# A change to a kernel

A Trainium2 kernel in Tile. Each change is traced through the code before it is run; then its result is given, and at the end why.

## The inputs

From the reference program:

~~~python
kernel_name = 'mk_decoder_postln_d1_seqx_r4_0be323'
~~~

The reference program's inputs, by name, type and shape:

~~~text
x: float32 [16, 256, 256]
ctx_1024: float32 [16, 256, 256]
L0_attn_A: float32 [256]
L0_attn_B: float32 [256, 256]
L0_attn_W: float32 [256, 256]
L0_attn_b: float32 [256]
L0_xattn_Wq: float32 [256, 256]
L0_xattn_bq: float32 [256]
L0_xattn_Wk: float32 [256, 256]
L0_xattn_bk: float32 [256]
L0_xattn_Wv: float32 [256, 256]
L0_xattn_bv: float32 [256]
L0_xattn_Wo: float32 [256, 256]
L0_xattn_bo: float32 [256]
L0_ffn_router_w1: float32 [256, 128]
L0_ffn_router_w2: float32 [128, 16]
L0_ffn_w1: float32 [16, 256, 512]
L0_ffn_w2: float32 [16, 256, 512]
L0_ffn_w3: float32 [16, 512, 256]
~~~

## The kernel

This version passes the check below. Parts that the changes do not touch are left out, as marked.

~~~python
from contextlib import ExitStack
import concourse.bass as bass
import concourse.tile as tile
from concourse import mybir
from concourse.masks import make_identity
from concourse._compat import with_exitstack
F32 = mybir.dt.float32
F32R = mybir.dt.float32r
I32 = mybir.dt.int32
U32 = mybir.dt.uint32
AF = mybir.ActivationFunctionType
ALU = mybir.AluOpType
AX = mybir.AxisListType
PSUM = bass.MemoryType.PSUM
DRAM = bass.MemoryType.DRAM
P = 128
B, S, D = 16, 256, 256
H, DK = 16, 16
WINDOW = 50
E, DFF, RH = 16, 512, 128
CAP = 64
HALF = P // E
PAIRS = B // 2
EPS = 1e-5
# ... lines 25 to 34 stand in the diff
    while live:
        for g in list(live):
            try:
                next(g)
            except StopIteration:
                live.remove(g)
def chain(*gens):
    for g in gens:
        yield from g
@with_exitstack
def decoder_layer(ctx: ExitStack, tc: tile.TileContext, a: dict, out: bass.AP):
    nc = tc.nc
    const = ctx.enter_context(tc.tile_pool(name="const", bufs=1))
    small = ctx.enter_context(tc.tile_pool(name="small", bufs=4))
    dram = ctx.enter_context(tc.tile_pool(name="dram", bufs=1, space=DRAM))
    keep = ctx.enter_context(tc.tile_pool(name="keep", bufs=1))
    ps_m = ctx.enter_context(tc.tile_pool(name="ps_m", bufs=2, space=PSUM))
# ... lines 52 to 57 stand in the diff
    ident = const.tile([P, P], F32, name="ident")
    make_identity(nc, ident)
    identr = const.tile([P, P], F32R, name="identr")
    dve.tensor_copy(identr, ident)
    neghalf = const.tile([P, 4], F32, name="neghalf")
    pool.memset(neghalf, -0.5)
    mask = const.tile([P, 164], F32, name="mask")
    pool.memset(mask, 0.0)
    for half in range(2):
        rows = mask[64 * half : 64 * half + 64]
        for sign in (1, -1):
            pool.affine_select(
                out=rows, in_=rows, pattern=[[sign, 164]], compare_op=ALU.is_ge,
# ... lines 71 to 76 stand in the diff
    idx_g = const.tile([P, E, PAIRS], I32, name="idx_g")
    wgt = const.tile([P, E, PAIRS], F32, name="wgt")
    x2d = [dram.tile([2 * S, D], F32, name=f"x2d_{j}") for j in range(PAIRS)]
    accd = [dram.tile([2 * S, D], F32, name=f"accd_{j}") for j in range(PAIRS)]
    def layernorm(dst, y, n, name, last=False):
        st = small.tile([P, n, 6], F32, tag="st", name=f"st_{name}")
        mv = small.tile([P, n, 2], F32, tag="mv", name=f"mv_{name}")
        for c in range(n):
            dve.bn_stats(st[:, c, :], y[:, c, :])
            dve.bn_aggr(mv[:, c, :], st[:, c, :])
        ve = small.tile([P, n], F32, tag="ve", name=f"ve_{name}")
        pool.tensor_scalar(ve, mv[:, :, 1], EPS, None, ALU.add)
        rstd = small.tile([P, n], F32, tag="rstd", name=f"rstd_{name}")
        pool.tensor_tensor(rstd, ve, neghalf[:, :n], ALU.pow)
        if last:
            shift = small.tile([P, n], F32, tag="shift", name=f"shift_{name}")
            dve.scalar_tensor_tensor(shift, mv[:, :, 0], -1.0, rstd, ALU.mult, ALU.mult)
        for c in range(n):
            if last:
                act.activation(
                    dst[:, c, :], y[:, c, :], AF.Identity, bias=shift[:, c : c + 1],
                    scale=rstd[:, c : c + 1],
                )
            else:
                dve.tensor_scalar(
                    dst[:, c, :], y[:, c, :], mv[:, c, 0:1], rstd[:, c : c + 1],
# ... lines 103 to 127 stand in the diff
        rope = wf.tile([P, 2, 2, DK], F32, name="rope")
        WoT = wa.tile([P, 2, 2, D], F32R, name="WoT")
# ... lines 130 to 152 stand in the diff
            for c in range(2):
                for n, src in enumerate((kS[b % 2], qS[b % 2])):
                    nc.tensor.transpose(
                        ps[:, n, c * P : (c + 1) * P],
                        src[:, c, 2 * i : 2 * i + 2].rearrange("p h t d -> p (h t d)"), identr,
# ... lines 158 to 274 stand in the diff
                for c in range(2):
                    nc.tensor.transpose(
# ... lines 277 to 282 stand in the diff
            for c in range(2):
                dve.bn_stats(st[:, c, :], y[:, c, :])
                dve.bn_aggr(mv[:, c, :], st[:, c, :])
            return mv
        def deviation(mv, name):
            ve = small.tile([P, 2], F32, tag="ve", name=f"ve_{name}")
            pool.tensor_scalar(ve, mv[:, :, 1], EPS, None, ALU.add)
            rstd = small.tile([P, 2], F32, tag="rstd", name=f"rstd_{name}")
            pool.tensor_tensor(rstd, ve, neghalf[:, :2], ALU.pow)
            return rstd
        def centred(dst, y, mv, rstd):
            for c in range(2):
                dve.tensor_scalar(
# ... lines 296 to 302 stand in the diff
            hf = DK // 2
            nv, t1v, t2v = (t.rearrange("p c (h d) -> p c h d", d=DK) for t in (n, t1, t2))
            cos = rope[:, :, 0, :].unsqueeze(2).to_broadcast([P, 2, H, DK])
            sin = rope[:, :, 1, :].unsqueeze(2).to_broadcast([P, 2, H, DK])
            eng.tensor_tensor(t1v, nv, cos, ALU.mult)
            yield
# ... lines 309 to 468 stand in the diff
            else:
# ... lines 470 to 476 stand in the diff
            idx = keep.tile([P, CAP], U32, tag="idx", name=f"idx_{half}")
            cur = lg
            for r in range(CAP // 8):
                at = slice(8 * r, 8 * r + 8)
                dve.max(out=top[:, at], in_=cur)
                dve.max_index(out=idx[:, at], in_max=top[:, at], in_values=cur)
                if r < CAP // 8 - 1:
                    rest = keep.tile([P, S], F32, tag="rest", name=f"rest_{half}_{r}", bufs=2)
                    dve.match_replace(
                        out=rest, in_to_replace=top[:, at], in_values=cur, imm_value=LOWEST
                    )
                    cur = rest
                step += 1
                yield step, LATE
            nm = small.tile([P, 1], F32, tag="rm", name=f"rm_{half}")
            dve.tensor_scalar(nm, top[:, 0:1], -1.0, None, ALU.mult)
            ex = keep.tile([P, S], F32, tag="rest", name=f"ex_{half}", bufs=2)
            total = small.tile([P, 1], F32, tag="rt", name=f"rt_{half}")
            act.activation(ex, lg, AF.Exp, bias=nm, accum_out=total)
            pt = keep.tile([P, CAP], F32, tag="pt", name=f"pt_{half}")
            act.activation(pt, top, AF.Exp, bias=nm)
            yield step + 1, LATE
            rt = small.tile([P, 1], F32, tag="rr", name=f"rr_{half}")
            dve.reciprocal(rt, total)
            dve.tensor_scalar(pt, pt, rt, None, ALU.mult)
            sm = small.tile([P, 1], F32, tag="rs", name=f"rs_{half}")
            dve.tensor_reduce(sm, pt, AX.X, ALU.add)
            dve.tensor_scalar(sm, sm, 1e-9, None, ALU.add)
            rs = small.tile([P, 1], F32, tag="ri", name=f"ri_{half}")
            dve.reciprocal(rs, sm)
            yield step + 2, LATE
            twice = keep.tile([P, 2, 2, CAP], F32, tag="twice", name=f"twice_{half}")
            for i in range(2):
                dve.tensor_copy(twice[:, 0, i, :], idx)
                dve.tensor_scalar(twice[:, 1, i, :], pt, rs, None, ALU.mult)
            js = slice(half * HALF // 2, (half + 1) * HALF // 2)
            for n, dst in ((0, idx_g), (1, wgt)):
                yield step + 3 + 2 * n, TENSOR
                ps = ps_m.tile([P, HALF // 2, 2, E], F32, tag="m", name=f"pi_{half}_{n}")
                nc.tensor.transpose(
                    ps.rearrange("p j i e -> p (j i e)"),
                    twice[:, n].rearrange("p i c -> p (i c)"), ident,
                )
                yield step + 4 + 2 * n, FIRST
                for i in range(2):
                    rows = slice(CAP * i, CAP * i + CAP)
                    dve.tensor_scalar(
                        dst[rows, :, js].rearrange("p e j -> p j e"), ps[rows, :, i, :],
# ... lines 525 to 591 stand in the diff
                self.gen, self.start = gen, start
                self.at = next(gen)
            def go(self, step, slot):
                while self.at == (step - self.start, slot):
                    now, self.at = self.at, next(self.gen, None)
                    if self.at is None:
# ... lines 598 to 609 stand in the diff
        def slot(step, n):
# ... lines 611 to 633 stand in the diff
    gat = ctx.enter_context(tc.tile_pool(name="gat", bufs=4))
    wpools = [ctx.enter_context(tc.tile_pool(name=f"experts{i}", bufs=1)) for i in range(3)]
    big = ctx.enter_context(tc.tile_pool(name="big", bufs=2))
    mid = ctx.enter_context(tc.tile_pool(name="mid", bufs=3))
    ps_g = ctx.enter_context(tc.tile_pool(name="ps_g", bufs=2, space=PSUM))
    ps_x = ctx.enter_context(tc.tile_pool(name="ps_x", bufs=2, space=PSUM))
    raw_of, matrices, gathered = {}, {}, {}
    def load_expert(e):
        if e >= E:
            return
        r1 = raws.tile([P, 2, DFF], F32, tag="r1", name=f"r1_{e}")
        r2 = raws.tile([P, 2, DFF], F32, tag="r2", name=f"r2_{e}")
        r3 = raws.tile([P, 4, D], F32, tag="r3", name=f"r3_{e}")
# ... lines 647 to 650 left out
    def split_expert(e):
        if e >= E:
            return
        ws = []
        for i, r in enumerate(raw_of.pop(e)):
            w = wpools[e % 3].tile([P, 2] + list(r.shape[1:]), F32R, tag=f"w{i}", name=f"w{i}_{e}")
            ws.append(w)
            for k in range(2):
                n = r.shape[1] // 2
                at = slice(k * n, (k + 1) * n)
                split(w[:, 0, at], w[:, 1, at], r[:, at], act, dve)
                yield
        matrices[e] = ws
        load_expert(e + 2)
    def gather(e, j0, nj):
        xT = big.tile([P, 2, 2, nj * P], F32R, tag="xT", name=f"xT_{e}_{j0}")
        for h in range(nj // 2):
            ps = ps_x.tile([P, 2, 2 * P], F32, tag="x", name=f"ptr_{e}_{j0}_{h}")
            for n in range(2):
                j = j0 + 2 * h + n
                xg = gat.tile([P, D], F32, tag="xg", name=f"xg_{e}_{j}")
                pool.indirect_dma_start(
                    out=xg, out_offset=None, in_=x2d[j][:, :],
                    in_offset=bass.IndirectOffsetOnAxis(ap=idx_g[:, e, j : j + 1], axis=0),
                )
                for k in range(2):
                    nc.tensor.transpose(
                        ps[:, k, n * P : (n + 1) * P], xg[:, k * P : (k + 1) * P], ident
                    )
            at = slice(2 * h * P, 2 * (h + 1) * P)
            split(xT[:, 0, :, at], xT[:, 1, :, at], ps)
            yield
        gathered[e, j0] = xT
    def outputs(e, j0, nj, w3, hT):
        for h in range(nj // 2):
            py = ps_m.tile([P, 2, D], F32, tag="m", name=f"py_{e}_{j0}_{h}")
            for n in range(2):
                at = (2 * h + n) * P
                i = 0
                for f in range(4):
                    for l, r in PASSES:
                        nc.tensor.matmul(
                            py[:, n, :], hT[:, l, f, at : at + P], w3[:, r, f, :],
# ... lines 694 to 696 left out
            for n in range(2):
                j = j0 + 2 * h + n
                y = mid.tile([P, D], F32, tag="y", name=f"y_{e}_{j}", bufs=4)
                act.activation(y, py[:, n, :], AF.Copy, scale=wgt[:, e, j : j + 1])
                pool.indirect_dma_start(
                    out=accd[j][:, :],
                    out_offset=bass.IndirectOffsetOnAxis(ap=idx_g[:, e, j : j + 1], axis=0),
                    in_=y, in_offset=None, compute_op=ALU.add,
# ... lines 705 to 708 left out
    waiting = []
    def hidden(e, j0, nj):
        xT = gathered.pop((e, j0))
        w1, w2, w3 = matrices[e]
        cols = nj * P
        hT = big.tile([P, 2, 4, cols], F32R, tag="hT", name=f"eh_{e}_{j0}")
        for f in range(4):
            pair = []
            for w, tag in ((w1, "g"), (w2, "u")):
                ps = ps_g.tile([P, cols], F32, tag=tag, name=f"p{tag}_{e}_{j0}_{f}")
                i = 0
                for k in range(2):
                    for l, r in PASSES:
                        nc.tensor.matmul(
                            ps, w[:, l, k, f * P : (f + 1) * P], xT[:, r, k, :],
# ... lines 724 to 726 left out
                pair.append(ps)
            gate = mid.tile([P, cols], F32, tag="gate", name=f"gate_{e}_{j0}_{f}")
            act.activation(gate, pair[0], AF.Silu)
            h = mid.tile([P, cols], F32, tag="h", name=f"h_{e}_{j0}_{f}")
            dve.tensor_tensor(h, gate, pair[1], ALU.mult)
            split(hT[:, 0, f, :], hT[:, 1, f, :], h)
            yield
            if f == 1 and waiting:
                yield from waiting.pop()
        waiting.append(outputs(e, j0, nj, w3, hT))
    def finish(j):
        x3 = mid.tile([P, 4, D], F32, tag="x3", name=f"x3_{j}", bufs=4)
# ... lines 739 to 750 left out
    for n, unit in enumerate(units):
        side = []
        if n + 1 < len(units):
            side.append(gather(*units[n + 1]))
# ... lines 755 to 768 left out
def kernel(**inputs):
# ... lines 770 to 772 left out
    def plain(name):
        return np.ascontiguousarray(inputs[name])
    def turned(name):
# ... lines 776 to 811 left out
~~~

## The check

Each version is built for the chip and then run in the instruction-level simulator with its race detector on. The run must end, and the outputs must be finite and agree with the reference within bounds. A version can fail by a data race, a semaphore race, a deadlock, NaN or inf, wrong values, a read of memory that it has not written, or a refusal by the build. The simulator fills memory that was never written with NaN and refuses most reads of bytes that still belong to an earlier tile. Tile gives a tile its slot at its first write; tiles of one tag take their slots in the order in which the code first writes them, while other ready work may be reordered; a deadlock over slots is found when the kernel is built.

## Change 1, to the kernel above

~~~diff
--- before.py
+++ after.py
@@ -25,10 +25,8 @@
 MASKED = -float(2 ** 30)
 LOWEST = -3.0e38
 HIGHEST = 3.0e38
-AHEAD = 3
+LAG = 6
 KEYS = ((0, 114), (14, 178), (78, 242), (142, 256))
-PCOL = (0, 128 + 14, 384 + 78, 640 + 14)
-PAD = 768
 PASSES = ((0, 0), (0, 1), (1, 0))
 def run(*gens):
     live = list(gens)
@@ -52,6 +50,8 @@
     act, dve, pool = nc.scalar, nc.vector, nc.gpsimd
     def copy(eng, dst, src):
         (eng.copy if eng is act else eng.tensor_copy)(dst, src)
+    def remainder(dst, src):
+        dve.tensor_tensor(dst[:, 1], src, dst[:, 0].bitcast(F32), ALU.subtract)
     def split(hi, lo, src, hi_eng=act, lo_eng=dve):
         copy(hi_eng, hi, src)
         lo_eng.tensor_tensor(lo, src, hi.bitcast(F32), ALU.subtract)
@@ -71,6 +71,7 @@
                 fill=MASKED, base=WINDOW - sign * 50, channel_multiplier=-sign,
             )
     masks = (mask[:, 50:164], mask[:, 0:164], mask[:, 0:164], mask[:, 0:114])
+    maskT = const.tile([P, 2, 192], F32R, name="maskT")
     second = const.tile([P, 1], F32, name="second")
     pool.memset(second[:CAP], 0.0)
     pool.memset(second[CAP:], float(S))
@@ -103,25 +104,24 @@
                     ALU.subtract, ALU.mult,
                 )
     with ExitStack() as actx:
-        io = actx.enter_context(tc.tile_pool(name="io", bufs=2))
-        scr = actx.enter_context(tc.tile_pool(name="scr", bufs=2))
+        io = actx.enter_context(tc.tile_pool(name="io", bufs=1))
+        scr = actx.enter_context(tc.tile_pool(name="scr", bufs=1))
         wf = actx.enter_context(tc.tile_pool(name="wf", bufs=1))
         wa = actx.enter_context(tc.tile_pool(name="wa", bufs=1))
         ring = actx.enter_context(tc.tile_pool(name="ring", bufs=2))
-        ps_s = actx.enter_context(tc.tile_pool(name="ps_s", bufs=2, space=PSUM))
-        ps_t = actx.enter_context(tc.tile_pool(name="ps_t", bufs=2, space=PSUM))
         ps_h = actx.enter_context(tc.tile_pool(name="ps_h", bufs=1, space=PSUM))
-        ps_o = actx.enter_context(tc.tile_pool(name="ps_o", bufs=1, space=PSUM))
+        ps_s = actx.enter_context(tc.tile_pool(name="ps_s", bufs=1, space=PSUM))
+        ps_x = actx.enter_context(tc.tile_pool(name="ps_x", bufs=2, space=PSUM))
+        ps_o = actx.enter_context(tc.tile_pool(name="ps_o", bufs=2, space=PSUM))
         def tiles(where, shape, dt, n, name):
             return [where.tile(shape, dt, name=f"{name}{i}") for i in range(n)]
-        def zero(t):
-            pool.memset(t.bitcast(F32) if t.dtype == F32R else t, 0.0)
+        def fill(t, eng=pool, value=0.0):
+            eng.memset(t.bitcast(F32) if t.dtype == F32R else t, value)
         def both(t):
             return t.to_broadcast([P, 2, D])
-        BT, WT, WkT, WvT = (
-            wf.tile([P, 2, D], F32, name=f"w_{n}") for n in ("BT", "WT", "WkT", "WvT")
+        BT, WT, WkT, WvT, WqT = (
+            wf.tile([P, 2, 2, D], F32R, name=f"w_{n}") for n in ("BT", "WT", "WkT", "WvT", "WqT")
         )
-        WqT = wf.tile([P, 2, 2, D], F32R, name="w_WqT")
         b_s5, bk, bq, bo = (wf.tile([P, 1, D], F32, name=n) for n in ("b_s5", "bk", "bq", "bo"))
         ab = wf.tile([P, 2], F32, name="ab")
         abc = wf.tile([P, 2, S], F32, name="abc")
@@ -130,23 +130,29 @@
         rw1 = keep.tile([P, 2, 2, RH], F32R, name="rw1")
         rw2 = keep.tile([P, 2 * P - E], F32, name="rw2")
         v_ring = tiles(wa, [P, 2, H, 2 * DK], F32, 3, "v")
-        q_ring = tiles(wa, [P, 4, 2, 64], F32R, AHEAD + 2, "qb")
-        p_ring = tiles(wa, [P, PAD], F32, 3, "p")
+        ones = wa.tile([P, 2, 2 * DK], F32, name="ones")
+        k_ring = tiles(wa, [P, 4, S], F32R, 3, "kh")
+        q_ring = tiles(wa, [P, 4, 4, 2, 64], F32R, 3, "qh")
         qS, kS = (tiles(wa, [P, 2, H, 4, DK], F32R, 2, n) for n in ("qS", "kS"))
-        loaded, ready, placed, attended, logits = {}, {}, {}, {}, {}
-        turned, score_ps, prob_ps, probs, sums = {}, {}, {}, {}, {}
+        plain = scr.tile([P, 2, 192], F32, tag="kn", name="plain_mask")
+        pool.memset(plain, 0.0)
+        for c in range(2):
+            for sign in (1, -1):
+                pool.affine_select(
+                    out=plain[:, c], in_=plain[:, c], pattern=[[sign, 192]],
+                    compare_op=ALU.is_ge, fill=MASKED, base=WINDOW - sign * 64 * c,
+                    channel_multiplier=-sign,
+                )
+        dve.tensor_copy(maskT, plain)
+        ready, attended, logits = {}, {}, {}
+        turned, row_ps, maxima_of, col_ps, probs, po_of = {}, {}, {}, {}, {}, {}
         def rows_of(name):
             return a[name].rearrange("(k p) n -> p k n", p=P)
-        def load(b):
-            if b >= B:
-                return
-            xt, xT, ct = (
-                io.tile([P, 2, D], F32, tag=n, name=f"{n}_{b}") for n in ("xt", "xT", "ct")
-            )
-            nc.sync.dma_start(xT, a["xT"][b].rearrange("(k p) s -> p k s", p=P))
-            nc.sync.dma_start(xt, a["x"][b].rearrange("(c p) d -> p c d", p=P))
-            nc.sync.dma_start(ct, a["ctxT"][b].rearrange("(k p) s -> p k s", p=P))
-            loaded[b] = (xt, xT, ct)
+        def load(name, b):
+            t = io.tile([P, 2, D], F32, tag=name, name=f"{name}_{b}")
+            src = a[name][b]
+            nc.sync.dma_start(t, src.rearrange("(k p) n -> p k n", p=P))
+            return t
         def heads(t):
             b, i = divmod(t, 8)
             ps = ps_h.tile([P, 2, S], F32R, tag="h", name=f"qk_{b}_{i}")
@@ -158,117 +164,115 @@
                     )
             turned[t] = ps
         def heads_out(t):
+            n, j = divmod(t, 4)
+            ps = turned.pop(t)
+            act.copy(k_ring[n % 3][:, j], ps[:, 0])
+            for h in range(2):
+                rows = slice(64 * h, 64 * h + 64)
+                act.copy(
+                    q_ring[n % 3][rows, j, :, h, :],
+                    ps[rows, 1].rearrange("p (w q) -> p w q", w=4),
+                )
+        def scores(t, s):
             b, i = divmod(t, 8)
-            ps = turned.pop(t)
-            kq = ring.tile([P, 2, S], F32R, tag="kq", name=f"kq_{b}_{i}", bufs=AHEAD + 2)
-            copy(dve if i % 4 == 3 else act, kq, ps)
-            qT = q_ring[t % len(q_ring)]
-            for hd in range(2):
-                rows = slice(64 * hd, 64 * hd + 64)
-                nc.sync.dma_start(
-                    qT[rows, :, hd, :].bitcast(F32),
-                    kq[rows, 1].bitcast(F32).rearrange("p (w q) -> p w q", w=4),
-                )
-            placed[t] = (qT, kq)
-        def scores(t):
+            n, j = divmod(t, 4)
+            sc = ps_s.tile([P, 2, 164], F32, tag="s", name=f"sc_{b}_{i}_{s}")
+            for w in (2 * s, 2 * s + 1):
+                k0, k1 = KEYS[w]
+                row_ps[t, w] = sc[:, w % 2, : k1 - k0]
+                nc.tensor.matmul(
+                    row_ps[t, w], q_ring[n % 3][:, j, w].rearrange("p h q -> p (h q)"),
+                    k_ring[n % 3][:, j, k0:k1], start=True, stop=True,
+                )
+        def maxima(t, s):
+            n, j = divmod(t, 4)
+            if n not in maxima_of:
+                maxima_of[n] = ring.tile([P, 4, 4], F32, tag="nm", name=f"nm_{n}")
+            for w in (2 * s, 2 * s + 1):
+                n_k = KEYS[w][1] - KEYS[w][0]
+                sn = ring.tile([P, 164], F32, tag="sn", name=f"sn_{t}_{w}", bufs=1)
+                dve.tensor_tensor_reduce(
+                    out=sn[:, :n_k], in0=row_ps.pop((t, w)), in1=masks[w], scale=-1.0,
+                    scalar=HIGHEST, op0=ALU.add, op1=ALU.min,
+                    accum_out=maxima_of[n][:, j, w : w + 1],
+                )
+        def maxima_rows(t):
+            n, j = divmod(t, 4)
+            if j < 3:
+                return
+            ps = ps_h.tile([16, P], F32, tag="h", name=f"nmT_{n}")
+            nc.tensor.transpose(ps, maxima_of.pop(n).rearrange("p j w -> p (j w)"), ident)
+            nr = ring.tile([16, 2, P], F32R, tag="nr", name=f"nr_{n}")
+            split(nr[:, 0], nr[:, 1], ps)
+            for h in range(2):
+                for part in range(2):
+                    at = 64 * h + 48 + part
+                    nc.sync.dma_start(
+                        q_ring[n % 3][at : at + 1, :, :, h, :].bitcast(F32),
+                        nr[:, part, 64 * h : 64 * h + 64].bitcast(F32),
+                    )
+        def columns(t, c):
             b, i = divmod(t, 8)
-            qT, kq = placed.pop(t)
-            for s in range(2):
-                sc = ps_s.tile([P, 2, 164], F32, tag="s", name=f"sc_{b}_{i}_{s}")
-                for j in range(2):
-                    w = 2 * s + j
-                    k0, k1 = KEYS[w]
-                    nc.tensor.matmul(
-                        sc[:, j, : k1 - k0], qT[:, w].rearrange("p h q -> p (h q)"),
-                        kq[:, 0, k0:k1], start=True, stop=True,
-                    )
-                    score_ps[t, w] = sc[:, j, : k1 - k0]
-        def exponents(t):
+            n, j = divmod(t, 4)
+            ps = ps_x.tile([P, 2, 192], F32, tag="x", name=f"st_{b}_{i}_{c}")
+            nc.tensor.matmul(
+                ps, identr, maskT[:, c : c + 1].to_broadcast([P, 2, 192]),
+                start=True, stop=False, skip_group_check=True,
+            )
+            for h in range(2):
+                rows = slice(64 * h, 64 * h + 64)
+                nc.tensor.matmul(
+                    ps[:, h], k_ring[n % 3][rows, j, c * P : (c + 1) * P],
+                    q_ring[n % 3][rows, j, c : c + 3, h, :], start=False, stop=True,
+                    skip_group_check=True,
+                )
+            col_ps[t, c] = ps
+        def exponents(t, c):
             b, i = divmod(t, 8)
-            sn = ring.tile([P, 4, 164], F32, tag="sn", name=f"sn_{b}_{i}")
-            nm = small.tile([P, 4], F32, tag="nm", name=f"nm_{b}_{i}")
-            sm = small.tile([P, 4], F32, tag="sm", name=f"sm_{b}_{i}")
-            p = p_ring[t % len(p_ring)]
-            for w in range(4):
-                n = KEYS[w][1] - KEYS[w][0]
-                dve.tensor_tensor_reduce(
-                    out=sn[:, w, :n], in0=score_ps.pop((t, w)), in1=masks[w],
-                    scale=-(DK ** -0.5), scalar=HIGHEST, op0=ALU.add, op1=ALU.min,
-                    accum_out=nm[:, w : w + 1],
-                )
-                act.activation(
-                    p[:, PCOL[w] : PCOL[w] + n], sn[:, w, :n], AF.Exp,
-                    bias=nm[:, w : w + 1], scale=-1.0, accum_out=sm[:, w : w + 1],
-                )
-            probs[t] = (p, sm)
-        def normalised(t):
-            b, i = divmod(t, 8)
-            p, sm = probs[t]
-            rc = small.tile([P, 4], F32, tag="rc", name=f"rc_{b}_{i}")
-            dve.reciprocal(rc, sm)
-            for ws, n in ((slice(1, 3), 164), (slice(0, 4, 3), 114)):
-                at, step = PCOL[ws.start], (PCOL[2] - PCOL[1], PCOL[3] - PCOL[0])[n == 114]
-                pv = bass.AP(
-                    p.tensor, p.offset + at, [list(p.ap[0]), [step, 2], [1, n]]
-                )
-                pool.tensor_tensor(
-                    pv, pv, rc[:, ws].unsqueeze(2).to_broadcast([P, 2, n]), ALU.mult
-                )
-        def transpose(t):
-            b, i = divmod(t, 8)
-            p, _ = probs.pop(t)
-            prob_ps[t] = []
-            for c, blocks in ((0, (0, 1, 3)), (1, (2, 4, 5))):
-                ps = ps_t.tile([P, 3, 2, 64], F32, tag="t", name=f"pp_{b}_{i}_{c}")
-                for n, blk in enumerate(blocks):
-                    nc.tensor.transpose(
-                        ps[:, n].rearrange("p h q -> p (h q)"), p[:, blk * P : (blk + 1) * P],
-                        ident,
-                    )
-                prob_ps[t].append(ps)
-        def transpose_out(t):
-            b, i = divmod(t, 8)
-            pT = ring.tile([P, 2, 3, 2, 64], F32, tag="pT", name=f"pT_{b}_{i}", bufs=3)
-            for c, ps in enumerate(prob_ps.pop(t)):
-                copy((act, dve)[c], pT[:, c], ps)
-            probs[t, "T"] = pT
-        def values(t):
+            if c == 0:
+                probs[t] = ring.tile([P, 2, 2, 192], F32, tag="pT", name=f"pT_{b}_{i}", bufs=3)
+            act.activation(probs[t][:, c], col_ps.pop((t, c)), AF.Exp, scale=DK ** -0.5)
+        def weighed(t, c, n):
             b, i = divmod(t, 8)
             g, j = divmod(i, 4)
-            pT = probs.pop((t, "T"))
-            v = v_ring[b % 3]
-            if j == 0:
-                sums[b, g] = ps_o.tile([P, S], F32, tag="o", name=f"po_{b}_{g}")
-            po = sums[b, g]
-            for c in range(2):
-                for hd in range(2):
-                    at = 64 * hd + 32 * (j // 2)
-                    nc.tensor.matmul(
-                        po[at : at + 32, 64 * c : 64 * c + 192], v[:, c, 2 * i + hd, :],
-                        pT[:, c, :, hd, :], start=(j % 2 == 0 and c == 0),
-                        stop=(j % 2 == 1 and c == 1), skip_group_check=True,
-                    )
+            if (b, g) not in po_of:
+                po_of[b, g] = ps_o.tile([P, 2, S], F32, tag="o", name=f"po_{b}_{g}")
+            for h in range(2):
+                at = 64 * h + 32 * (j % 2)
+                w = ones[:, j // 2] if n else v_ring[b % 3][:, c, 2 * i + h, :]
+                nc.tensor.matmul(
+                    po_of[b, g][at : at + 32, n, 64 * c : 64 * c + 192], w,
+                    probs[t][:, c, h, :], start=(j < 2 and c == 0 and n == 0),
+                    stop=(j >= 2 and c == 1), skip_group_check=True,
+                )
         def values_out(t):
             b, i = divmod(t, 8)
-            if i % 4 == 3:
-                oT = ring.tile([P, 2, S], F32R, tag="oT", name=f"oT_{b}_{i // 4}")
-                split(oT[:, 0], oT[:, 1], sums.pop((b, i // 4)))
-                attended.setdefault(b, []).append(oT)
-        def project(lhsT, w, name):
-            ps = ps_m.tile([P, 2, D], F32, tag="m", name=f"ps_{name}")
-            for c in range(2):
-                for k in range(2):
-                    nc.tensor.matmul(
-                        ps[:, c, :], lhsT[:, k, c * P : (c + 1) * P], w[:, k, :],
-                        start=(k == 0), stop=(k == 1),
-                    )
-            return ps
-        def project3(ps, lhsTs, ws):
+            g, j = divmod(i, 4)
+            if j < 3:
+                return
+            po = po_of.pop((b, g))
+            rc = ring.tile([P, S], F32, tag="rc", name=f"rc_{b}_{g}", bufs=1)
+            dve.reciprocal(rc, po[:, 1])
+            o = ring.tile([P, S], F32, tag="o", name=f"o_{b}_{g}", bufs=1)
+            dve.tensor_tensor(o, po[:, 0], rc, ALU.mult)
+            oT = ring.tile([P, 2, S], F32R, tag="oT", name=f"oT_{b}_{g}", bufs=3)
+            split(oT[:, 0], oT[:, 1], o, act, pool)
+            attended.setdefault(b, []).append(oT)
+        def project(ps, lhsTs, ws):
             n, last = 0, len(lhsTs) * len(PASSES) - 1
             for lhsT, w in zip(lhsTs, ws, strict=True):
                 for l, r in PASSES:
                     nc.tensor.matmul(ps, lhsT(l), w(r), start=(n == 0), stop=(n == last))
                     n += 1
+        def projected(src, w, name):
+            ps = ps_m.tile([P, 2, D], F32, tag="m", name=f"ps_{name}")
+            for c in range(2):
+                project(
+                    ps[:, c, :],
+                    [lambda l, k=k: src[:, l, k, c * P : (c + 1) * P] for k in range(2)],
+                    [lambda r, k=k: w[:, r, k, :] for k in range(2)],
+                )
+            return ps
         def transposed(src, name):
             ps = ps_m.tile([P, 2, S], F32, tag="m", name=f"ps_{name}")
             for k in range(2):
@@ -277,6 +281,10 @@
                         ps[:, k, c * P : (c + 1) * P], src[:, c, k * P : (k + 1) * P], ident
                     )
             return ps
+        def parts(src, tag, b, bufs=1):
+            t = scr.tile([P, 2, 2, S], F32R, tag=tag, name=f"{tag}_{b}", bufs=bufs)
+            split(t[:, 0], t[:, 1], src, act, dve if b < 1 else pool)
+            return t
         def statistics(y, name):
             st = small.tile([P, 2, 6], F32, tag="st", name=f"st_{name}")
             mv = small.tile([P, 2, 2], F32, tag="mv", name=f"mv_{name}")
@@ -296,7 +304,7 @@
                     dst[:, c, :], y[:, c, :], mv[:, c, 0:1], rstd[:, c : c + 1],
                     ALU.subtract, ALU.mult,
                 )
-        def rotation(n, r, eng, name):
+        def rotation(n, eng, name):
             t1, t2 = (
                 scr.tile([P, 2, D], F32, tag="t", name=f"t{i}_{name}", bufs=4) for i in (1, 2)
             )
@@ -309,160 +317,158 @@
             eng.tensor_tensor(t2v[:, :, :, :hf], nv[:, :, :, hf:], sin[:, :, :, :hf], ALU.mult)
             eng.tensor_tensor(t2v[:, :, :, hf:], nv[:, :, :, :hf], sin[:, :, :, hf:], ALU.mult)
             yield
-            eng.tensor_tensor(r, t1, t2, ALU.add)
-            yield
-        def parts_of(dst, src, high, rest):
-            sv = src.rearrange("p c (h d) -> p c h d", d=DK)
+            eng.tensor_tensor(t1, t1, t2, ALU.add)
+            yield t1v
+        def score_parts(dst, sv, high, rest, eng):
             for c in range(2):
                 act.copy(dst[:, c, :, high, :], sv[:, c].unsqueeze(2).to_broadcast([P, H, 2, DK]))
             yield
-            (dve if rest == 2 else pool).tensor_tensor(
+            eng.tensor_tensor(
                 dst[:, :, :, rest, :], sv, dst[:, :, :, 0, :].bitcast(F32), ALU.subtract
             )
             yield
         def front(b):
-            yield -3, LATE
-            if b > 0:
-                load(b)
-            yield 0, TENSOR
-            xt, xT, ct = loaded[b]
+            eng = dve if b < 1 else pool
+            yield -2, LATE
+            xT = load("xT", b)
+            yield 0, LATE
+            xr = parts(xT, "xr", b)
+            yield 2, TENSOR
             pu = ps_m.tile([P, 2, S], F32, tag="m", name=f"pu_{b}")
             for n in range(2):
-                for k in range(2):
-                    nc.tensor.matmul(
-                        pu[:, n, :], BT[:, k, n * P : (n + 1) * P], xT[:, k, :],
-                        start=(k == 0), stop=(k == 1),
-                    )
-            yield 0, LATE
-            xb = scr.tile([P, 2, D], F32, tag="xb", name=f"xb_{b}")
-            pool.tensor_tensor(xb, xt, both(b_s5), ALU.add)
-            yield 1, FIRST
+                project(
+                    pu[:, n, :],
+                    [lambda l, k=k: BT[:, l, k, n * P : (n + 1) * P] for k in range(2)],
+                    [lambda r, k=k: xr[:, r, k, :] for k in range(2)],
+                )
+            yield 3, LATE
+            xt = load("x", b)
             hT = scr.tile([P, 2, S], F32, tag="hT", name=f"hT_{b}")
             for n in range(2):
                 dve.tensor_tensor_scan(
                     hT[:, n, :], abc[:, n, :], pu[:, n, :], 0.0, ALU.mult, ALU.add
                 )
-            yield 2, TENSOR
-            py = project(hT, WT, f"y_{b}")
-            yield 3, FIRST
-            x1 = scr.tile([P, 2, D], F32, tag="y", name=f"y_{b}")
+            yield 4, LATE
+            hr = parts(hT, "hr", b)
+            yield 5, LATE
+            xb = scr.tile([P, 2, D], F32, tag="xb", name=f"xb_{b}")
+            pool.tensor_tensor(xb, xt, both(b_s5), ALU.add)
+            yield 6, TENSOR
+            py = projected(hr, WT, f"y_{b}")
+            yield 7, FIRST
+            x1 = scr.tile([P, 2, D], F32, tag="y", name=f"y_{b}", bufs=2)
             dve.tensor_tensor(x1, py, xb, ALU.add)
-            yield 3, LATE
+            yield 7, LATE
             mv = statistics(x1, f"a{b}")
-            yield 4, LATE
+            yield 8, LATE
             rstd = deviation(mv, f"a{b}")
-            yield 5, LATE
+            yield 9, LATE
             centred(x1, x1, mv, rstd)
-            yield 6, TENSOR
+            yield 10, TENSOR
             ps = transposed(x1, f"x1T_{b}")
-            yield 6, LATE
-            x1b = ring.tile([P, 2, D], F32, tag="x1b", name=f"x1b_{b}", bufs=4)
+            yield 11, FIRST
+            x1T = scr.tile([P, 2, 2, S], F32R, tag="x1T", name=f"x1T_{b}")
+            act.copy(x1T[:, 0], ps)
+            yield 11, LATE
+            remainder(x1T, ps)
+            yield 13, TENSOR
+            pq = projected(x1T, WqT, f"q_{b}")
+            yield 14, FIRST
+            qn = scr.tile([P, 2, D], F32, tag="qn", name=f"qn_{b}")
+            dve.tensor_tensor(qn, pq, both(bq), ALU.add)
+            yield 15, LATE
+            rot = rotation(qn, eng, f"q_{b}")
+            next(rot)
+            yield 16, LATE
+            next(rot)
+            yield 17, LATE
+            qr = next(rot)
+            yield 18, LATE
+            x1b = ring.tile([P, 2, D], F32, tag="x1b", name=f"x1b_{b}", bufs=3)
             pool.tensor_tensor(x1b, x1, both(bo), ALU.add)
             ready[b] = x1b
-            yield 7, FIRST
-            x1T = scr.tile([P, 2, 2, S], F32R, tag="x1T", name=f"x1T_{b}", bufs=1)
-            split(x1T[:, 0], x1T[:, 1], ps)
-            yield 9, TENSOR
-            pq = ps_m.tile([P, 2, D], F32, tag="m", name=f"pq_{b}")
-            for c in range(2):
-                project3(
-                    pq[:, c, :],
-                    [lambda l, k=k: x1T[:, l, k, c * P : (c + 1) * P] for k in range(2)],
-                    [lambda r, k=k: WqT[:, r, k, :] for k in range(2)],
-                )
-            yield 10, FIRST
-            qn = scr.tile([P, 2, D], F32, tag="n", name=f"qn_{b}")
-            dve.tensor_tensor(qn, pq, both(bq), ALU.add)
-            yield 11, LATE
-            qr = scr.tile([P, 2, D], F32, tag="qr", name=f"qr_{b}", bufs=1)
-            rot = rotation(qn, qr, dve if b == 0 else pool, f"q_{b}")
-            next(rot)
-            next(rot)
-            yield 12, LATE
-            next(rot)
-            yield 13, LATE
-            out = parts_of(qS[b % 2], qr, slice(0, 2), 2)
+            out = score_parts(qS[b % 2], qr, slice(0, 2), 2, eng)
             next(out)
-            yield 14, LATE
+            yield 19, LATE
             next(out)
         def front_context(b):
-            yield 3, TENSOR
-            xt, xT, ct = loaded.pop(b)
-            pk = project(ct, WkT, f"k_{b}")
-            yield 4, FIRST
-            kn = scr.tile([P, 2, D], F32, tag="n", name=f"kn_{b}")
+            eng = dve if b < 1 else pool
+            yield 3, LATE
+            ct = load("ctxT", b)
+            yield 5, LATE
+            cr = parts(ct, "cr", b, 2)
+            yield 7, TENSOR
+            pk = projected(cr, WkT, f"k_{b}")
+            yield 8, FIRST
+            kn = scr.tile([P, 2, D], F32, tag="kn", name=f"kn_{b}")
             dve.tensor_tensor(kn, pk, both(bk), ALU.add)
-            yield 5, TENSOR
-            pv = project(ct, WvT, f"v_{b}")
-            yield 5, LATE
-            kr = scr.tile([P, 2, D], F32, tag="kr", name=f"kr_{b}", bufs=1)
-            rot = rotation(kn, kr, dve if b == 0 else pool, f"k_{b}")
+            yield 13, LATE
+            rot = rotation(kn, eng, f"k_{b}")
             next(rot)
-            yield 6, FIRST
-            v = v_ring[b % 3]
-            for pos in range(2):
-                for c in range(2):
-                    dst = v[:, c].rearrange("p (j s h) d -> p j s h d", s=2, h=2)
-                    src = pv[:, c].rearrange("p (j s h d) -> p j s h d", s=2, h=2, d=DK)
-                    copy(
-                        (act, dve)[pos], dst[:, :, pos, :, pos * DK : pos * DK + DK],
-                        src[:, :, pos],
-                    )
-            yield 6, LATE
+            yield 14, LATE
             next(rot)
-            yield 7, LATE
-            next(rot)
-            yield 8, LATE
-            out = parts_of(kS[b % 2], kr, slice(0, 3, 2), 1)
+            yield 15, LATE
+            kr = next(rot)
+            yield 16, LATE
+            out = score_parts(kS[b % 2], kr, slice(0, 3, 2), 1, eng)
             next(out)
-            yield 9, LATE
+            yield 17, TENSOR
+            pv = projected(cr, WvT, f"v_{b}")
+            yield 17, LATE
             next(out)
+            yield 18, FIRST
+            v = v_ring[b % 3].rearrange("p c (g s r) d -> p (c g) s r d", g=2, s=2)
+            src = pv.rearrange("p c (g s r d) -> p (c g) s r d", g=2, s=2, d=DK)
+            for s in range(2):
+                act.copy(v[:, :, s, :, s * DK : s * DK + DK], src[:, :, s])
         def back(b):
-            yield 12, TENSOR
+            yield 18, TENSOR
             outs, x1b = attended.pop(b), ready.pop(b)
             pz = ps_m.tile([P, 2, D], F32, tag="m", name=f"pz_{b}")
             for c in range(2):
-                project3(
+                project(
                     pz[:, c, :],
                     [lambda l, g=g: outs[g][:, l, c * P : (c + 1) * P] for g in range(2)],
                     [lambda r, g=g: WoT[:, r, g, :] for g in range(2)],
                 )
-            yield 13, FIRST
+            yield 19, FIRST
             x2 = keep.tile([P, 2, D], F32, tag="x2", name=f"x2_{b}", bufs=2)
             dve.tensor_tensor(x2, pz, x1b, ALU.add)
-            yield 13, LATE
+            yield 19, LATE
             mv = statistics(x2, f"b{b}")
-            yield 14, LATE
+            yield 20, LATE
             rstd = deviation(mv, f"b{b}")
-            yield 15, LATE
+            yield 21, LATE
             centred(x2, x2, mv, rstd)
-            yield 16, TENSOR
+            yield 22, TENSOR
             ps = transposed(x2, f"x2T_{b}")
-            yield 16, LATE
+            yield 22, LATE
             rows = slice((b % 2) * S, (b % 2 + 1) * S)
             for dst in (x2d, accd):
                 nc.sync.dma_start(dst[b // 2][rows, :].rearrange("(c p) d -> p c d", p=P), x2)
-            yield 17, FIRST
+            yield 23, FIRST
             x2T = keep.tile([P, 2, 2, S], F32R, tag="x2T", name=f"x2T_{b}")
-            split(x2T[:, 0], x2T[:, 1], ps)
-            yield 18, TENSOR
+            act.copy(x2T[:, 0], ps)
+            yield 23, LATE
+            remainder(x2T, ps)
+            yield 24, TENSOR
             pr = ps_m.tile([P, S], F32, tag="m", name=f"pr_{b}")
-            project3(
+            project(
                 pr, [lambda l, k=k: rw1[:, l, k, :] for k in range(2)],
                 [lambda r, k=k: x2T[:, r, k, :] for k in range(2)],
             )
-            yield 19, FIRST
+            yield 25, FIRST
             th = keep.tile([P, S], F32, tag="th", name=f"th_{b}")
             act.activation(th, pr, AF.Tanh, scale=0.5)
-            yield 19, LATE
+            yield 25, LATE
             rh = keep.tile([P, S], F32, tag="rh", name=f"rh_{b}")
             dve.scalar_tensor_tensor(rh, th, 1.0, pr, ALU.add, ALU.mult)
-            yield 21, TENSOR
+            yield 27, TENSOR
             i = b % HALF
             at = P - E - E * i
             pl = ps_m.tile([P, S], F32, tag="m", name=f"pl_{b}")
             nc.tensor.matmul(pl, rw2[:, at : at + P], rh, start=True, stop=True)
-            yield 22, FIRST
+            yield 28, FIRST
             if i == 0:
                 logits[b // HALF] = keep.tile([P, S], F32, tag="lg", name=f"lg_{b}", bufs=2)
                 dve.tensor_scalar(logits[b // HALF], pl, 0.5, None, ALU.mult)
@@ -470,7 +476,7 @@
                 lg = logits[b // HALF]
                 dve.scalar_tensor_tensor(lg, pl, 0.5, lg, ALU.mult, ALU.add)
         def route(half):
-            step = 23
+            step = 29
             yield step, LATE
             lg = logits.pop(half)
             top = keep.tile([P, CAP], F32, tag="top", name=f"top_{half}")
@@ -525,67 +531,72 @@
                         second[rows] if n == 0 else 0.0, None, ALU.add,
                     )
         def prepare():
-            yield 0, FIRST
-            xt, xT, ct = (
-                io.tile([P, 2, D], F32, tag=n, name=f"{n}_0") for n in ("xt", "xT", "ct")
-            )
-            nc.sync.dma_start(xT, a["xT"][0].rearrange("(k p) s -> p k s", p=P))
-            nc.scalar.dma_start(BT, rows_of("BT"))
+            yield -2, LATE
+            def raw(name, queue, like=None):
+                t = scr.tile([P, 2, RH if name == "rw1" else D], F32, tag="t",
+                             name=f"raw_{name}", bufs=4)
+                queue.dma_start(t, rows_of(name))
+                return t
+            raw_B = raw("BT", nc.scalar)
             nc.scalar.dma_start(ab, a["A"].rearrange("(k p) -> p k", p=P))
-            nc.sync.dma_start(xt, a["x"][0].rearrange("(c p) d -> p c d", p=P))
-            nc.scalar.dma_start(WT, rows_of("WT"))
-            nc.sync.dma_start(b_s5[:, 0, :], a["b"].partition_broadcast(P))
-            nc.sync.dma_start(ct, a["ctxT"][0].rearrange("(k p) s -> p k s", p=P))
-            loaded[0] = (xt, xT, ct)
-            nc.scalar.dma_start(WkT, rows_of("WkT"))
-            load(1)
-            dve.tensor_copy(abc, ab.unsqueeze(2).to_broadcast([P, 2, S]))
+            raw_W = raw("WT", nc.scalar)
+            nc.scalar.dma_start(b_s5[:, 0, :], a["b"].partition_broadcast(P))
+            raw_k = raw("WkT", nc.scalar)
             nc.scalar.dma_start(bk[:, 0, :], a["bk"].partition_broadcast(P))
             nc.scalar.dma_start(rope, a["rope"].rearrange("(c p) t d -> p c t d", p=P))
-            raw_q = scr.tile([P, 2, D], F32, tag="t", name="raw_q", bufs=4)
-            nc.sync.dma_start(raw_q, rows_of("WqT"))
-            nc.scalar.dma_start(WvT, rows_of("WvT"))
+            dve.tensor_copy(abc, ab.unsqueeze(2).to_broadcast([P, 2, S]))
+            split(BT[:, 0], BT[:, 1], raw_B)
+            yield 1, LATE
+            raw_q = raw("WqT", nc.sync)
             nc.scalar.dma_start(bq[:, 0, :], a["bq"].partition_broadcast(P))
+            split(WT[:, 0], WT[:, 1], raw_W)
+            yield 2, LATE
+            raw_v = raw("WvT", nc.sync)
+            split(WkT[:, 0], WkT[:, 1], raw_k)
+            fill(q_ring[0])
+            yield 3, LATE
             nc.scalar.dma_start(bo[:, 0, :], a["bo"].partition_broadcast(P))
             bvT = small.tile([P, 2], F32, tag="bvT", name="bvT", bufs=1)
             nc.scalar.dma_start(bvT, a["bv"].rearrange("(k p) -> p k", p=P))
-            raw_o = scr.tile([P, 2, D], F32, tag="t", name="raw_o", bufs=4)
-            nc.sync.dma_start(raw_o, rows_of("WoT"))
+            raw_o = raw("WoT", nc.sync)
+            split(WqT[:, 0], WqT[:, 1], raw_q)
+            for t in qS:
+                fill(t[:, :, :, 3, :])
+            for t in kS:
+                fill(t[:, :, :, 3, :], value=1.0)
+            yield 4, LATE
             raw_t = scr.tile([P, 2, D], F32, tag="t", name="raw_t", bufs=4)
-            src = a["WoT"].rearrange("(g j hd d) n -> j hd d g n", g=2, j=4, hd=2)
+            src = a["WoT"].rearrange("(g s r hd d) n -> r s hd d g n", g=2, s=2, r=2, hd=2)
             for hd in range(2):
-                for j in range(4):
-                    at = 64 * hd + 16 * j
-                    nc.sync.dma_start(raw_t[at : at + 16], src[j, hd])
-            raw_r = scr.tile([P, 2, RH], F32, tag="t", name="raw_r", bufs=4)
-            nc.sync.dma_start(raw_r, rows_of("rw1"))
-            yield 1, LATE
-            zero(q_ring[0])
-            zero(q_ring[1])
-            yield 2, LATE
-            split(WqT[:, 0], WqT[:, 1], raw_q)
-            for t in qS + kS:
-                zero(t[:, :, :, 3, :])
-            bvb = scr.tile([P, 2, P], F32, tag="n", name="bvb")
+                for r in range(2):
+                    for s in range(2):
+                        at = 64 * hd + 32 * r + 16 * s
+                        nc.sync.dma_start(raw_t[at : at + 16], src[r, s, hd])
+            split(WvT[:, 0], WvT[:, 1], raw_v)
+            fill(q_ring[1])
+            yield 5, LATE
+            raw_r = raw("rw1", nc.sync)
+            bvb = scr.tile([P, 2, P], F32, tag="qn", name="bvb")
             dve.tensor_copy(bvb, bvT.unsqueeze(2).to_broadcast([P, 2, P]))
-            yield 3, TENSOR
+            yield 6, TENSOR
             pb = ps_m.tile([P, D], F32, tag="m", name="pb")
             for k in range(2):
                 nc.tensor.matmul(pb, bvb[:, k, :], raw_o[:, k, :], start=(k == 0), stop=(k == 1))
-            yield 4, FIRST
+            yield 7, FIRST
             dve.tensor_tensor(bo[:, 0, :], pb, bo[:, 0, :], ALU.add)
-            yield 4, LATE
-            for t in v_ring[:2] + p_ring[:1]:
-                zero(t)
-            dve.memset(rw2, 0.0)
+            yield 7, LATE
+            for t in v_ring:
+                fill(t)
+            fill(ones)
+            for s in range(2):
+                fill(ones[:, s, s * DK : s * DK + DK], value=1.0)
+            fill(rw2)
             nc.sync.dma_start(rw2[:, P - E : P], a["rw2"])
-            yield 7, LATE
-            for t in q_ring[2:] + p_ring[1:]:
-                zero(t)
+            fill(q_ring[2])
+            yield 8, LATE
             split(WoT[:, 0], WoT[:, 1], raw_t)
-            yield 8, LATE
+            yield 9, LATE
             split(rw1[:, 0], rw1[:, 1], raw_r)
-            zero(v_ring[2])
         FIRST, TENSOR, LATE = range(3)
         class Side:
             def __init__(self, gen, start):
@@ -598,12 +609,13 @@
                         return False
                     assert self.at > now
                 return True
-        start = [8 * b - 18 for b in range(B)]
-        start[1] = start[0] + 2
-        T = start[0] - 3
+        start = [8 * b - 22 for b in range(B)]
+        context_start = list(start)
+        start[1] = start[0] + 4
+        T = start[0] - 2
         sides = [Side(prepare(), start[0])]
         for b in range(B):
-            sides += [Side(front(b), start[b]), Side(front_context(b), start[b])]
+            sides += [Side(front(b), start[b]), Side(front_context(b), context_start[b])]
             sides.append(Side(back(b), 8 * b))
             if b % HALF == HALF - 1 and b < B - 1:
                 sides.append(Side(route(b // HALF), 8 * b))
@@ -611,23 +623,26 @@
             for s in list(sides):
                 if not s.go(step, n):
                     sides.remove(s)
-        def at(fn, t):
+        def at(fn, t, *args):
             if 0 <= t < 8 * B:
-                fn(t)
+                fn(t, *args)
         with tc.manual_schedule():
             while sides:
                 slot(T, FIRST)
-                at(values_out, T - 4)
-                at(normalised, T - 1)
-                at(transpose, T - 2)
-                at(values, T - 3)
-                slot(T, TENSOR)
-                at(heads_out, T + AHEAD - 1)
-                at(exponents, T)
-                at(transpose_out, T - 2)
+                at(values_out, T - LAG - 3)
+                at(heads_out, T + 2)
+                for c in range(2):
+                    at(scores, T, c)
+                    at(maxima, T, c)
+                    at(weighed, T - LAG - 1, c, 0)
+                    at(weighed, T - LAG - 2, c, 1)
+                    at(columns, T - LAG, c)
+                    at(exponents, T - LAG, c)
+                    if c == 0:
+                        slot(T, TENSOR)
                 slot(T, LATE)
-                at(heads, T + AHEAD)
-                at(scores, T + 1)
+                at(maxima_rows, T - 1)
+                at(heads, T + 3)
                 T += 1
         routing = route(1)
     raws = ctx.enter_context(tc.tile_pool(name="raws", bufs=2))
~~~

### Trace

1. The hunks, in order.
 - Constants: `AHEAD`, `PCOL`, `PAD` go and `LAG = 6` comes.
 - `remainder` is added; it is a DVE subtract reading PSUM.
 - `maskT`, F32R [P,2,192], is added.
 - Pools: `io` and `scr` go to one buffer. PSUM becomes `ps_h` 1, `ps_s` 1, `ps_x` 2, `ps_o` 2, beside `ps_m` 2.
 - Weights are split into hi/lo. `ones`, `k_ring` and a new `q_ring` come; `p_ring` goes.
 - Attention: row maxima, their transpose sent by DMA into `q_ring`, transposed scores in `columns`, exp, then weighted and plain sums in one `ps_o` tile.
 - `front`, `front_context`, `back`, `route`, `prepare`: new steps.
 - Main loop: `slot(T, TENSOR)` now stands inside the `c` loop, between the two halves.

2. PSUM banks. 2+1+1+2+2 = 8. The `ps_o` tile is 2·256·4 = 2048 B, one bank; `sc` is 1312 B; `st` is 1536 B. This fits.

3. SBUF, per partition, in bytes: `wa` 86272 (v 12288, ones 256, k 12288, q 24576, qS/kS 32768, WoT 4096); `wf` about 26912; `scr` 40960; `io` 6144; `ring` 26400; `keep` about 19136; `const` about 4320; `small` about 1568. The sum is 211712 against about 208 KiB. It is tight but below the limit on the printed tiles.

4. Is the mask of `columns` right? Key is p+128c, query is f+64c. The select value is 50 + sign·(f−p−64c), so it keeps |query−key| ≤ 50. `maxima` yields −max of the raw masked score. It lands as hi and lo in rows 64h+48 and 64h+49, where `kS` part 3 holds 1.0 and `qS` part 3 holds 0. Exp with scale `DK ** -0.5` gives the shifted softmax. Source partition 4j+w matches destination (j, w). Values close.

5. Rings. Group n's maxima leave at T = 4n+4; the first `columns` is at 4n+6 and the last at 4n+9; `heads_out` of group n+3 overwrites from 4n+10. `heads(0)` at T=−3 LATE follows `score_parts` for q at −22+19 = −3 and for k at −5. For b=1, q ends at 1, k at 3, and `heads(8)` runs at 5. `x1b` with three buffers: written 8b−4, read 8b+19, reused 8b+20. The `t` tag: raw_v follows the split of raw_B, raw_o that of raw_W, raw_t that of raw_k, raw_r that of raw_q; k0 takes its slots at T=−9, after raw_r's split at −13. All close.

6. `ps_o` flags. `start` is set for j<2, c=0, n=0: j=0 clears quadrants 0 and 2, j=1 clears 1 and 3. n=1 columns then find clear bits and overwrite; columns 192..255 of c=1 likewise. j=2 and 3 add through the other 16 columns of `v`/`ones`. The Trainium skill's PSUM page states this rule of clearing by bank and quadrant. `values_out` is one step after the last n=1. Closed.

7. In `columns`, `k_ring[n % 3][rows, j, ...]` takes 64 rows at 0 or at 64, and both matmuls write `ps[:, h]` of one bank. The columns are disjoint, but the row tiles differ. The Trainium skill's PSUM page says writes from different row tiles into one bank and quadrant must be kept apart by software, and collide on the chip. Tile gives two PE instructions queue order only. No printed line separates h=0 from h=1. This is a real hazard for hardware; whether the race detector flags it is not shown. It stays open.

8. `ps_m`, two buffers. Which steps allocate in one TENSOR slot? Residues of T mod 8: `front` (start ≡ 2) at 2,6,10,13 gives 4,0,4,7; context at 7,17 gives 1,3; `back` at 18,22,24,27 gives 2,6,0,3. At most two coincide. `route` adds more: `step = 29`, eight increments give 37, so `pi` is allocated at 40 and 42 from start 56, that is T=96 and T=98.

9. T=96 by hand. `back(9)`: 72+24 = 96 allocates `pr_9`. `front(14)`: 90+6 = 96 allocates `py_14`. `route(0)`: `pi_0_0`. Side order is route (after b=7), then back 9, then front 14. Three tiles of tag "m" meet two slots. `pi_0_0` is read by `dve.tensor_scalar` after `yield step + 4 + 2 * n, FIRST`, so at T=97 FIRST. `pr_9` is read at 97 FIRST as well. `py_14`'s first matmul on PE must wait for the DVE reads at 97.

10. Did three tiles also meet in the passing code? There, route 36 gives T=92; back 10 at 80+12 = 92; front 13 at 86+6 = 92. Yes. But there `slot(T, TENSOR)` came after `transpose` and `values`, and the DVE work between it and the next FIRST (`exponents`, `transpose_out`) read only PE results issued earlier: `scores` for T was issued in the previous iteration. PE waited while DVE went on, so it resolved.

11. Now the loop is: c=0 work, `slot(T, TENSOR)`, then c=1: `at(scores, T, 1)`, `at(maxima, T, 1)`. T=96 is below 8·B = 128, so both run. `scores(96, 1)` stands behind `py_14` on PE. `maxima(96, 1)` is on DVE, reads `row_ps` from that matmul, and stands ahead of the `pi_0_0` read at 97 FIRST. The chain is: `py_14` waits for `pi_0_0`'s slot; that read is behind `maxima(96, 1)` on DVE; that waits for `scores(96, 1)`, which is behind `py_14` on PE. The cycle closes if each engine keeps the written order, and the loop is under `with tc.manual_schedule():`. If PE work were hoisted past the blocked write, the cycle would open; the printed code does not suggest hoisting under a manual schedule.

12. At T=98 the route tile meets only back at residue 2, so two tiles; no second cycle there.

13. Weighing. The slot cycle at T=96 comes from the printed steps and would be met at build time, before any run. The row-tile writes in `columns` are the second fault, met only in the simulator if it models them. Values, rings and space closed. The forecast is a deadlock over the `ps_m` slots, with doubt resting on how strictly the manual order is kept.

Verdict before the run: it deadlocks (chance of passing: 33 in 100).

### Result

The version deadlocked.

~~~text
DeadlockException: Deadlock detected!
Tile ps_y_14_6936 (needed by I-6937, InstMatmult from kernel.py::265) is waiting for a slot of tag 'm' of pool 'ps_m' (bufs=2); all of that tag's slots are held by pi_0_0_6927, pr_9_6929.
If the tiles on a line above must be live at the same time, raise bufs= for their tag or give some of them another tag.
  line 823, in kernel: with tile.TileContext(nc, schedule_with_timeline_sim=True) as tc:
~~~

## Trying a fix

Steps 9 to 11 found this: `py_14` waits in `ps_m` (bufs=2) while `pi_0_0` and `pr_9` hold the slots at T=96. The repair needs free slots for both `pi` tiles; residues 2 and 6 offer one, counting holds until LATE, so T=98 and T=102 serve.

~~~diff
--- before.py
+++ after.py
@@ -518,5 +518,5 @@
             js = slice(half * HALF // 2, (half + 1) * HALF // 2)
             for n, dst in ((0, idx_g), (1, wgt)):
-                yield step + 3 + 2 * n, TENSOR
+                yield step + 5 + 4 * n, TENSOR
                 ps = ps_m.tile([P, HALF // 2, 2, E], F32, tag="m", name=f"pi_{half}_{n}")
                 nc.tensor.transpose(
@@ -524,5 +524,5 @@
                     twice[:, n].rearrange("p i c -> p (i c)"), ident,
                 )
-                yield step + 4 + 2 * n, FIRST
+                yield step + 6 + 4 * n, FIRST
                 for i in range(2):
                     rows = slice(CAP * i, CAP * i + CAP)
~~~

At T=98 only `pz` shares tag "m" with the first `pi`, at T=102 only the x2 transpose; both `pi` tiles are read by the next FIRST, before `pq` arrives at T=103. Yields stay ordered and equal in number, and no space is added. Remaining doubts are the tight SBUF total, the two row tiles in `columns`, the values, and the left-out lines that drive `route(1)`. Chance of passing: 68 in 100.

The patched version failed with a data race.

~~~text
PsumBankConflict: PSUM bank conflict (core 0): PE WRITE(st_0_0_0_802) and the earlier PE WRITE(st_0_0_0_802) both use PSUM bank 4, partitions 0-31, and nothing orders them: the earlier instruction is PE instruction #247 and engine PE is only synchronized with PE instructions through #239. PSUM collision: two Tensor Engine matmuls from different row tiles (stationary operands at SBUF partitions 0 and 64, tiling mode 64x128) write the same PSUM bank quadrant (partitions 0-127 and 0-127) without ordering. The PE array runs different row tiles of one tiling mode concurrently; on trn2 this is NRT error 1004 (PSUM_COLLISION) at 4 or more fp32 columns per matmul and silently wrong sums at 1-2 columns. Order the two with a semaphore wait, or put them on different banks. (neuron-cc's scheduler fences such pairs, in a pass concourse does not run; Tile serializes the accesses to each PSUM bank.)
[cut]
~~~

### A second try, on top of the first

The build no longer stops over tag "m": the first fault is gone, and one that it hid shows, the one step 7 left open. The message, cut at its end, has both writes on `st_0_0_0_802`, bank 4, with PE instruction #247 as the earlier one and PE synchronized only through #239. In `columns`, h=0 contracts partitions 0 to 63 and h=1 contracts 64 to 127; each writes 128 partitions of one `ps`. The change's `rows` slices set this off. The repair must keep both heads off different row tiles of one bank. Contracting all 128 rows does it without more PSUM: `fill(q_ring[0])` and its siblings zero each slot, and `heads_out` and `maxima_rows` write head h only in its own rows, so the other head adds zero. No other printed matmul slices its contraction rows.

~~~diff
--- before.py
+++ after.py
@@ -221,8 +221,7 @@
             )
             for h in range(2):
-                rows = slice(64 * h, 64 * h + 64)
                 nc.tensor.matmul(
-                    ps[:, h], k_ring[n % 3][rows, j, c * P : (c + 1) * P],
-                    q_ring[n % 3][rows, j, c : c + 3, h, :], start=False, stop=True,
+                    ps[:, h], k_ring[n % 3][:, j, c * P : (c + 1) * P],
+                    q_ring[n % 3][:, j, c : c + 3, h, :], start=False, stop=True,
                     skip_group_check=True,
                 )
~~~

Both score matmuls now use the full 128 rows, like the mask matmul and `scores`, so no row tiles share the bank. The key rows are finite and the other head's query rows stay zero, so the sums do not change. Bank, slot and space counts stay the same. The check stopped early, so a later race, among the DMA writes into `q_ring` for one, or wrong values may still be hidden. Chance of passing: 77 in 100.

The patched version passed the check.

The run confirms both patches together: the build finds no slot cycle and no bank conflict is reported; it was not run on a chip. The second patch cures the row-tile fault and gives up the two heads' separate 64-row tiles. "The repair must keep both heads off different row tiles of one bank" is too strong: the message also allows "Order the two with a semaphore wait". The run between the two shows that the first patch alone ended the slot deadlock; the second patch was not run without the first.

## Why change 1 failed

The deciding rule, given by the first message, is that a third tile of a tag with `bufs=2` waits for a slot while both slots are held by other tiles. The old kernel also met three `m` tiles, at T = 92 (56 + 36, 80 + 12, 86 + 6). There DVE's work before the next FIRST used PE results issued before the slot, so no cycle closed. In the changed loop `at(scores, T, c)` and `at(maxima, T, c)` for c = 1 come after `slot(T, TENSOR)`, which closes it.

The second rule is on the Trainium skill's PSUM page: different row tiles may not write one bank and quadrant at the same time, and software keeps them apart. Queue order on PE does not. The old `scores` and `values` contracted all 128 partitions.

On a chip. The build stops while the instructions are being ordered, so no program exists and nothing reaches a chip.

The trace in hindsight. Steps 9 to 11 decided the verdict and hold. The sums 37, 96, 98, 92 and 211712 recount.

Step 8's "At most two coincide" left out `pb` and the shifted start of `front(1)`: with `prepare` and `front(0)` at -22 + 6 and `front(1)` at -18 + 2, three tiles meet at T = -16. Scores do not run yet, and DVE has no work ahead of the `pb` read at -15 FIRST that needs PE results from behind the blocked matmul. Step 11 rested partly on a reading of `tc.manual_schedule()`; the result fits it.

Step 7's doubt was right: once the build went through, the checker flagged the row tiles in `columns`. In the patched version both heads contract the same 128 rows, so the row tiles are gone.

To carry over. When side work with few PSUM slots is moved ahead of main-loop matmuls on the same queue, count the tiles of that tag held in each step, with one-off generators such as `route` and `prepare` included. Then check whether the reader that frees a slot stands behind work needing a matmul issued after the blocked one. Where matmuls slice their contraction rows, check also that different row tiles do not write one bank and quadrant unordered.
